# A change to a kernel

A Trainium2 kernel in raw Bass. Each change is traced through the code before it is run; then its result is given, and at the end why.

## The inputs

From the reference program:

~~~python
kernel_name = 'mk_pixart_seq_d4_seqx_r8_343de7'
~~~

The reference program's inputs, by name, type and shape:

~~~text
x: float32 [4, 512, 128]
cond_1024: float32 [4, 128]
ctx_1024: float32 [4, 77, 128]
mask_BxS2_ik0: int32 [4, 77]
mask_BxS2_bf1: bool [4, 77]
mask_SxS_bk0: bool [512, 512]
L0_xcond_W_mod: float32 [128, 768]
L0_xcond_b_mod: float32 [768]
L0_xcond_W_qkv: float32 [128, 384]
L0_xcond_b_qkv: float32 [384]
L0_xcond_W_proj: float32 [128, 128]
L0_xcond_b_proj: float32 [128]
L0_xcond_W_qc: float32 [128, 128]
L0_xcond_b_qc: float32 [128]
L0_xcond_W_kvc: float32 [128, 256]
L0_xcond_b_kvc: float32 [256]
L0_xcond_W_cproj: float32 [128, 128]
L0_xcond_b_cproj: float32 [128]
L0_xcond_W_mlp1: float32 [128, 512]
L0_xcond_b_mlp1: float32 [512]
L0_xcond_W_mlp2: float32 [512, 128]
L0_xcond_b_mlp2: float32 [128]
L1_xcond_w_ada: float32 [128, 1152]
L1_xcond_b_ada: float32 [1152]
L1_xcond_w_qkv: float32 [128, 384]
L1_xcond_b_qkv: float32 [384]
L1_xcond_w_so: float32 [128, 128]
L1_xcond_b_so: float32 [128]
L1_xcond_w_q: float32 [128, 128]
L1_xcond_b_q: float32 [128]
L1_xcond_w_kv: float32 [128, 256]
L1_xcond_b_kv: float32 [256]
L1_xcond_w_co: float32 [128, 128]
L1_xcond_b_co: float32 [128]
L1_xcond_w_m1: float32 [128, 1024]
L1_xcond_b_m1: float32 [1024]
L1_xcond_w_m2: float32 [512, 128]
L1_xcond_b_m2: float32 [128]
L2_xcond_ln1_g: float32 [128]
L2_xcond_ln1_b: float32 [128]
L2_xcond_ln3_g: float32 [128]
L2_xcond_ln3_b: float32 [128]
L2_xcond_ln2_g: float32 [128]
L2_xcond_ln2_b: float32 [128]
L2_xcond_sa_wq: float32 [128, 128]
L2_xcond_sa_bq: float32 [128]
L2_xcond_sa_wk: float32 [128, 128]
L2_xcond_sa_bk: float32 [128]
L2_xcond_sa_wv: float32 [128, 128]
L2_xcond_sa_bv: float32 [128]
L2_xcond_sa_wo: float32 [128, 128]
L2_xcond_sa_bo: float32 [128]
L2_xcond_ca_wq: float32 [128, 128]
L2_xcond_ca_bq: float32 [128]
L2_xcond_ca_wk: float32 [128, 128]
L2_xcond_ca_bk: float32 [128]
L2_xcond_ca_wv: float32 [128, 128]
L2_xcond_ca_bv: float32 [128]
L2_xcond_ca_wo: float32 [128, 128]
L2_xcond_ca_bo: float32 [128]
L2_xcond_tp_w: float32 [128, 384]
L2_xcond_tp_b: float32 [384]
L2_xcond_w1: float32 [128, 512]
L2_xcond_b1: float32 [512]
L2_xcond_w2: float32 [512, 128]
L2_xcond_b2: float32 [128]
L3_xcond_adaLN_W: float32 [128, 1152]
L3_xcond_adaLN_b: float32 [1152]
L3_xcond_norm1_w: float32 [128]
L3_xcond_qkv_W: float32 [128, 384]
L3_xcond_attn_out_W: float32 [128, 128]
L3_xcond_normc_w: float32 [128]
L3_xcond_cq_W: float32 [128, 128]
L3_xcond_ck_W: float32 [128, 128]
L3_xcond_cv_W: float32 [128, 128]
L3_xcond_co_W: float32 [128, 128]
L3_xcond_norm2_w: float32 [128]
L3_xcond_mlp_W1: float32 [128, 512]
L3_xcond_mlp_b1: float32 [512]
L3_xcond_mlp_W2: float32 [512, 128]
L3_xcond_mlp_b2: float32 [128]
~~~

## The kernel

This version passes the check below. Parts that the changes do not touch are left out, as marked.

~~~python
from contextlib import ExitStack
import numpy as np
import concourse.bass as bass
from concourse import mybir
F32 = mybir.dt.float32
BF16 = mybir.dt.bfloat16
I32 = mybir.dt.int32
U8 = mybir.dt.uint8
ALU = mybir.AluOpType
ACT = mybir.ActivationFunctionType
AX_X = mybir.AxisListType.X
P = 128
B, N, C = 4, 512, 128
H, HD = 16, 8
LC = 77
HG = 4
G = H // HG
TT = N // P
VW = 32
SCALE = float(HD) ** -0.5
MASKED = -float(2 ** 100)
TAKEN = -3.0e38
SHIFT, WIN, TOPK = 32, 64, 16
LAYERS = 4
FULL = (0, 2, 3)
PAIRS = ((0, 2), (0, 1), (1, 1), (0, 0), (1, 0), (2, 0))
RUNS = ((0, 1, 2), (1, 2, 1), (3, 3, 0))
STACK_M = 73
STACK = 76
EPS = (1e-6, 1e-6, 1e-5, 1e-5)
NMOD = (6, 9, 3, 9)
HID = 512
WIDTHS = [
# ... lines 34 to 38 left out
COLS = [
# ... lines 40 to 44 left out
ROWS = 6
GATE = [(2, None, 5), (2, 5, 8), (0, 1, 2), (2, 5, 8)]
MODS = [((0, 1), None, (3, 4)), ((0, 1), (3, 4), (6, 7)), (None, None, None), ((0, 1), (3, 4), (6, 7))]
def offsets(widths):
    out, at = [], 0
    for layer in widths:
        here = {}
        for name, w in layer.items():
            here[name] = at
            at += w
        out.append(here)
    return out, at
W_AT, W_ALL = offsets(WIDTHS)
C_AT, C_ALL = offsets(COLS)
class Signal:
    def __init__(self, ctx, nc, name, per, start=0, step=1):
        self.sem = ctx.enter_context(nc.semaphore(name))
        self.name, self.per, self.start, self.step = name, per, start, step
    def value(self, layer, b, k):
        fixed = self.start + B * sum(self.per[:layer]) + k
        if isinstance(b, int):
            return self.step * (fixed + b * self.per[layer])
        return b * (self.step * self.per[layer]) + self.step * fixed
def x_steps(layer):
    attention = G * TT + LAG if layer == 1 else 4 * (G * TT + 1)
    rest = 1 + 3 + 3 + (G * TT + LAG) + 3 + 2 + 5
    return 1 + attention, rest
def y_steps(layer):
    return (2, 3) if layer == 1 else (4 + EARLY, 1 + H * TT - EARLY + 1)
def interleave(nx, ny, places):
    order, done = [], 0
    for i in range(nx):
        while done < ny and places(done) <= i:
            order.append("Y")
            done += 1
        order.append("X")
    return order + ["Y"] * (ny - done)
def body_order(x_layer, y_layer):
    xs = x_steps(x_layer) if x_layer is not None else (0, 0)
    ys = y_steps(y_layer) if y_layer is not None else (0, 0)
    if y_layer == 1:
        places = lambda i: (0, 5)[i], lambda i: 2 + 5 * i
    elif x_layer == 1:
        places = lambda i: (0, 4, 6, 8)[i] if i < 4 else 12 + (i - 4) // 4, lambda i: i
    else:
        places = lambda i: (0, 5, 8, 10)[i] if i < 4 else FIRST_A + (i - 4), \
                 lambda i: 1 + i * LATE_A
    return interleave(xs[0], ys[0], places[0]), interleave(xs[1], ys[1], places[1])
def run(eng, x_stream, y_stream, second_prologue):
    def body(x_at, y_at):
        gx = x_stream(*x_at) if x_at else None
        gy = y_stream(*y_at, x_at) if y_at else None
        for phase in body_order(x_at and x_at[0], y_at and y_at[0]):
            for which in phase:
                next(gx if which == "X" else gy)
        for g in (gx, gy):
            assert g is None or next(g, "end") == "end"
    body(None, (0, 0))
    second_prologue()
    for l in range(LAYERS):
        with eng.Fori(0, B - 1) as b:
            body((l, b), (l, b + 1))
        body((l, B - 1), (l + 1, 0) if l + 1 < LAYERS else None)
EARLY = 42
FIRST_A, LATE_A = 31, 0.7
LAG = 3
ACT_LAG = 2
LOADS = 4
def build(nc, a, out):
    ctx = ExitStack()
    with ctx:
        def sb(name, shape, dt=F32):
            return ctx.enter_context(nc.sbuf_tensor(name, shape, dt))
        def sem(name):
            return ctx.enter_context(nc.semaphore(name))
        x = sb("x", [P, B * N])
        w = sb("w", [P, W_ALL])
        cols = sb("cols", [P, C_ALL])
        rows = sb("rows", [P, LAYERS * ROWS * C])
        ident = sb("ident", [P, P])
        identb = sb("identb", [P, P], BF16)
        headmask = sb("headmask", [P, H])
        winbias = sb("winbias", [P, P], BF16)
# ... lines 128 to 149 left out
        kblk = sb("kblk", [P, H * LC])
        vc = sb("vc", [LC, H * VW])
        stat = sb("stat", [P, TT * 6])
        mv = sb("mv", [P, TT * 2])
# ... lines 154 to 164 left out
        split = sb("split", [P, 2 * 3 * N], BF16)
        vs = sb("vs", [P, TT * H * VW])
        qstack = sb("qstack", [P, H * N], BF16)
        kstack = sb("kstack", [P, H * N], BF16)
        mx = sb("mx", [P, TT * H])
        pt = sb("pt", [P, 2 * HG * N])
        e = sb("e", [P, 4 * HG * P])
        top = sb("top", [P, 2 * HG * 8])
# ... lines 173 to 179 left out
        z, hT = on, oT
        rest = gact[:, 2 * N:4 * N]
        rtmp = gact[:, 0:2 * N]
        msplit = split[0:H, 0:3 * N]
# ... lines 184 to 186 left out
        spick = gact[:, 0:2 * HG * LC]
        smask_u = pt[:, :].bitcast(U8)[:, 0:2 * TT * N]
        winb32 = e[:, 0:P]
        ctok = on[0:LC, :]
# ... lines 191 to 193 left out
        pairs = [ctx.enter_context(nc.psum_tensor(f"ps{i}", [P, 2 * N], F32)) for i in range(4)]
        ps = [pairs[i // 2][:, (i % 2) * N:(i % 2 + 1) * N] for i in range(8)]
        qk_dram = nc.dram_tensor("qk_parts", [2, 3, HD, H * N], BF16, kind="Internal").ap()
        m_dram = nc.dram_tensor("m_parts", [H, 3, N], BF16, kind="Internal").ap()
        def signal(name, per, start=0, step=1):
            return Signal(ctx, nc, name, per, start, step)
# ... lines 200 to 204 left out
        abank_full = signal("abank_full", per["a"])
        abank_read = signal("abank_read", per["a"], start=1)
        pv_done = signal("pv_done", per["pv"])
        obank_read = signal("obank_read", [8] * 4, start=1)
        batch_set = signal("batch_set", [1] * 4)
# ... lines 210 to 220 left out
        part_rest = signal("part_rest", per["pr"])
        part_back = signal("part_back", per["pb"])
        qk_split = signal("qk_split", [2 if l in FULL else 0 for l in range(4)])
        parts_out = signal("parts_out", [6 if l in FULL else 0 for l in range(4)], step=16)
# ... lines 225 to 241 left out
        def wcol(l, name, at=0, n=C):
            o = W_AT[l][name] + at
            return w[:, o:o + n]
        def col(l, name, j=0):
            o = C_AT[l][name] + j
            return cols[:, o:o + 1]
        def rowv(l, j, n=1):
            o = (l * ROWS + j) * C
            return rows[:, o:o + n * C]
        def aff(l, i, which, b):
            o = ((l * 3 + i) * 2 + which) * B
            return affine[:, bass.ds(b + o, 1)]
        def heads(ap, n):
            return ap.rearrange("p (h n) -> p h n", n=n)
        nk_of = {"win": P, "cross": LC, "topk": LC}
        def short_kind(l):
            return "topk" if l == 1 else "cross"
        def wait_apart(eng, sig, value):
            if not isinstance(value, int):
                value = eng.to_reg(value)
            eng.wait_ge(loaded, 16 * N_LOADS)
            eng.wait_ge(sig.sem, value)
        block = ctx.enter_context(nc.Block())
        @block.sync
        def _(sp):
# ... lines 267 to 279 left out
            def stacks(l, b, x_at):
# ... lines 281 to 289 left out
                for part in range(LOADS):
                    if x_at:
                        sp.wait_ge(pv_done.sem, pv_done.value(*x_at, ATT_PV[x_at[0]] * (part + 1) // LOADS))
                    c0, c1 = part * H // LOADS * N, (part + 1) * H // LOADS * N
                    for r0, n, kpart in RUNS:
# ... lines 295 to 318 left out
        def _(pe):
            def modulation(l, bank):
                rhs = condT if l == 3 else scondT
                for j in range(NMOD[l]):
                    mm = pe.matmul(bank[:, j * B:(j + 1) * B], wcol(l, "mod", j * C), rhs[:, :], start=True, stop=True)
                return mm
# ... lines 325 to 340 left out
            def y_stream(l, b, x_at):
                d = [0]
                def ybank():
                    pe.wait_ge(ybank_read.sem, ybank_read.value(l, b, max(d[0] - 1, 0)))
                    d[0] += 1
                    return ps[6 + (d[0] - 1) % 2]
                def filled(mm):
                    mm.then_inc(ybank_full.sem, 1)
                def read_y():
                    pe.wait_ge(ybank_read.sem, ybank_read.value(l, b, d[0]))
                def project(name, s_):
                    bank = ybank()
                    filled(pe.matmul(bank[:, :], wcol(l, name, s_ * C), yhT[:, :], start=True, stop=True))
                yield
                bank = ybank()
# ... lines 356 to 366 left out
                def values():
                    bank = ybank()
                    for t in range(TT):
                        mm = pe.matmul(bank[:, t * C:(t + 1) * C], yhT[:, t * P:(t + 1) * P], wcol(l, "qkv", 2 * C),
                                       start=True, stop=True)
                    filled(mm)
                if l == 1:
                    values()
                    yield
                else:
                    for i in range(H * TT):
# ... lines 378 to 385 left out
                        mm = pe.matmul(bank[:, :], qstack[0:STACK_M, h * N + t * P:h * N + (t + 1) * P],
                                       kstack[0:STACK_M, h * N:(h + 1) * N], start=True, stop=l != 3)
                        if l == 3:
                            mm = pe.matmul(bank[:, :], identb[:, :], smask[:, t * N:(t + 1) * N],
                                           start=False, stop=True)
                        filled(mm)
                        yield
# ... lines 393 to 399 left out
            def x_stream(l, b):
                d, na, pv, o = [0], [0], [0], [0]
                def xbank():
                    pe.wait_ge(xbank_read.sem, xbank_read.value(l, b, max(d[0] - 1, 0)))
                    d[0] += 1
                    return ps[2 + (d[0] - 1) % 2]
                def abank():
                    pe.wait_ge(abank_read.sem, abank_read.value(l, b, max(na[0] - 1, 0)))
                    na[0] += 1
                    return (na[0] - 1) % 2
                def obank():
                    pe.wait_ge(obank_read.sem, obank_read.value(l, b, max(o[0] - 1, 0)))
                    o[0] += 1
                    return ps[4 + (o[0] - 1) % 2]
                def filled(mm):
                    mm.then_inc(xbank_full.sem, 1)
                def read_x():
                    pe.wait_ge(xbank_read.sem, xbank_read.value(l, b, d[0]))
                def norm_T(i):
                    yield
                    bank = xbank()
                    for t in range(TT):
                        pe.wait_ge(z_ready.sem, z_ready.value(l, b, 4 * (i - 1) + t + 1))
                        mm = pe.transpose(bank[:, t * P:(t + 1) * P], z[:, t * P:(t + 1) * P], ident[:, :])
                    filled(mm)
                    yield
                    read_x()
                def out_proj(weight):
# ... lines 428 to 438 left out
                        pe.wait_ge(xbank_read.sem, xbank_read.value(l, b, first_d + t + 1))
                        mm = pe.transpose(bank[:, t * P:(t + 1) * P], on[:, t * P:(t + 1) * P], ident[:, :])
                    filled(mm)
                    yield
                    read_x()
                    bank = xbank()
                    for t in range(TT):
                        mm = pe.matmul(bank[:, t * C:(t + 1) * C], oT[:, t * P:(t + 1) * P], weight,
                                       start=True, stop=True)
                    filled(mm)
                    yield
                def short_attention(kind, n_sub):
                    nk = nk_of[kind]
                    queries = qwin if kind == "win" else qT
                    first_a = na[0]
                    for i in range(G * TT + LAG):
                        if i < G * TT:
                            g, t = divmod(i, TT)
                            q = queries[:, t * P:(t + 1) * P]
                            bank = xbank()
                            if kind == "win":
                                pe.wait_ge(kwin_ready.sem, kwin_ready.value(l, b, i + 1))
                                ks = kwin[:, (i % 2) * HG * P:(i % 2 + 1) * HG * P]
                                pe.matmul(bank[:, :], q, ks, start=True, stop=False)
                                mm = pe.matmul(bank[:, :].rearrange("p (h k) -> p h k", h=HG), identb[:, :],
                                               winbias[:, :].unsqueeze(1).broadcast_to([P, HG, P]),
                                               start=False, stop=True)
                            else:
                                masked = l in (2, 3)
                                mm = pe.matmul(bank[:, 0:HG * LC], q, kblk[:, g * HG * LC:(g + 1) * HG * LC],
                                               start=True, stop=not masked)
                                if masked:
                                    mrow = cmrow[:, bass.ds(b * LC + (l - 2) * B * LC, LC)]
                                    mm = pe.matmul(bank[:, 0:HG * LC].rearrange("p (h k) -> p h k", h=HG),
                                                   onesrow[:, :], mrow.unsqueeze(1).broadcast_to([1, HG, LC]),
                                                   start=False, stop=True)
                            filled(mm)
                        j = i - LAG
                        if j >= 0:
                            g, t = divmod(j, TT)
                            bank = ps[abank()]
                            if kind == "topk":
                                pe.wait_ge(sel_ready.sem, sel_ready.value(l, b, j + 1))
                            else:
                                pe.wait_ge(exp_ready.sem, exp_ready.value(l, b, n_sub + j + 1))
                            for h in range(HG):
                                ein = e[:, (j % 4) * HG * P + h * nk:(j % 4) * HG * P + (h + 1) * nk]
                                mm = pe.transpose(bank[0:nk, h * P:(h + 1) * P], ein, ident[:, :])
                            mm.then_inc(abank_full.sem, 1)
                            if t == TT - 1:
                                ob = obank()
                                pe.wait_ge(abank_read.sem, abank_read.value(l, b, first_a + j + 1))
                                pb = (g % 2) * HG * N
                                if kind == "win":
                                    for tt in range(TT):
                                        for h in range(HG):
                                            mm = pe.matmul(
                                                ob[h * VW:(h + 1) * VW, tt * P:(tt + 1) * P],
                                                vs[:, (tt * H + g * HG + h) * VW:(tt * H + g * HG + h + 1) * VW],
                                                pt[:, pb + h * N + tt * P:pb + h * N + (tt + 1) * P],
                                                start=True, stop=True)
                                else:
                                    for h in range(HG):
                                        mm = pe.matmul(ob[h * VW:(h + 1) * VW, :],
                                                       vc[:, (g * HG + h) * VW:(g * HG + h + 1) * VW],
                                                       pt[0:LC, pb + h * N:pb + (h + 1) * N], start=True, stop=True)
                                mm.then_inc(pv_done.sem, 1)
                                pv[0] += 1
                        yield
                if l != 1:
                    pe.wait_ge(mstack_in.sem, mstack_in.value(l, b, 2))
                yield
                if l == 1:
                    yield from short_attention("win", 0)
                else:
                    n_step = G * TT
                    ob = None
                    for i in range(n_step + 1):
                        j = i - 1
                        for half in range(2):
                            if i < n_step:
                                g, kt = divmod(i, TT)
                                pair = 2 * abank()
                                if i == 0 and half == 1:
                                    read_x()
                                for u in range(2):
                                    h = g * HG + 2 * half + u
                                    mm = pe.matmul(ps[pair + u][:, :],
                                                   kstack[0:STACK, h * N + kt * P:h * N + (kt + 1) * P],
                                                   qstack[0:STACK, h * N:(h + 1) * N], start=True, stop=l != 3)
                                    if l == 3:
                                        mm = pe.matmul(ps[pair + u][:, :], identb[:, :],
                                                       smask[:, (TT + kt) * N:(TT + kt + 1) * N],
                                                       start=False, stop=True)
                                mm.then_inc(abank_full.sem, 1)
                            yield
                            if j >= 0 and half == 1:
                                g, kt = divmod(j, TT)
                                if kt == 0:
                                    ob = obank()
                                pe.wait_ge(abank_read.sem, abank_read.value(l, b, 2 * j + 2))
                                for h in range(HG):
                                    hh = g * HG + h
                                    mm = pe.matmul(ob[h * VW:(h + 1) * VW, :],
                                                   vs[:, (kt * H + hh) * VW:(kt * H + hh + 1) * VW],
                                                   pt[:, (j % 2) * HG * N + h * N:(j % 2) * HG * N + (h + 1) * N],
                                                   start=kt == 0, stop=kt == TT - 1)
                                mm.then_inc(pv_done.sem, 1)
                                pv[0] += 1
                            yield
                pe.wait_ge(batch_set.sem, batch_set.value(l, b, 1))
                bank = xbank()
                for i, chunk in enumerate(GATE[l]):
                    if chunk is not None:
                        mm = pe.matmul(bank[:, i * C:(i + 1) * C], condB[:, :], wcol(l, "mod", chunk * C),
                                       start=True, stop=True)
                filled(mm)
                bank = xbank()
                pe.matmul(bank[:, 0:LC], wcol(l, "kvc"), ctxb[:, :], start=True, stop=True)
                filled(pe.matmul(bank[0:LC, P:2 * P], ctxb[:, :], wcol(l, "kvc", C), start=True, stop=True))
                yield
                pe.wait_ge(gated.sem, gated.value(l, b, 1))
                yield from out_proj(wproj[:, :])
                yield from norm_T(1)
                bank = xbank()
                filled(pe.matmul(bank[:, :], wcol(l, "qc"), hT[:, :], start=True, stop=True))
                yield
                read_x()
# ... lines 567 to 570 left out
                yield from norm_T(2)
                first_a = na[0]
                for c in range(4):
                    bank = ps[abank()]
                    pe.matmul(bank[:, :], wcol(l, "m1", c * C), hT[:, :], start=True, stop=True)\
                      .then_inc(abank_full.sem, 1)
                    if l == 1:
                        bank = xbank()
                        filled(pe.matmul(bank[:, :], wcol(l, "m1", HID + c * C), hT[:, :], start=True, stop=True))
                    yield
                if l == 1:
                    read_x()
                else:
                    pe.wait_ge(abank_read.sem, abank_read.value(l, b, first_a + 4))
                pe.wait_ge(gated.sem, gated.value(l, b, 3))
                bank = xbank()
# ... lines 587 to 593 left out
                check_count("a", l, na[0])
                check_count("pv", l, pv[0])
            run(pe, x_stream, y_stream, second_prologue)
        @block.scalar
        def _(act):
            first = W_AT[0]["proj"]
            act.dma_start(w[:, 0:first], a["w"][:, 0:first]).then_inc(loaded_first, 16)
            for l in range(LAYERS):
                lo = W_AT[l]["mod"]
                hi = lo + sum(WIDTHS[l].values())
                lo = max(lo, first)
                act.dma_start(w[:, lo:hi], a["w"][:, lo:hi]).then_inc(loaded_w[l], 16)
            act.wait_ge(loaded_first, 16 * N_FIRST)
            act.activation(scondT[:, :], condT[:, :], ACT.Silu).then_inc(silu_done, 1)
            def second_prologue():
                act.wait_ge(loaded, 16 * N_LOADS)
                act.wait_ge(vstep.sem, NPRO_V)
            act.sem_inc(abank_read.sem, 1)
            act.sem_inc(obank_read.sem, 1)
            act.sem_inc(xbank_read.sem, 1)
            def x_stream(l, b):
                na, pv, o = [0], [0], [0]
                def full():
                    na[0] += 1
                    act.wait_ge(abank_full.sem, abank_full.value(l, b, na[0]))
                    return (na[0] - 1) % 2
                def copy_out(rolled):
                    g = o[0] % G
                    bank = ps[4 + o[0] % 2]
                    o[0] += 1
                    act.wait_ge(pv_done.sem, pv_done.value(l, b, pv[0]))
                    if rolled:
                        act.activation(oe[:, g * N:g * N + SHIFT], bank[:, N - SHIFT:N], ACT.Copy)
                        act.activation(oe[:, g * N + SHIFT:(g + 1) * N], bank[:, 0:N - SHIFT], ACT.Copy)\
                           .then_inc(obank_read.sem, 1)
                    else:
                        act.activation(oe[:, g * N:(g + 1) * N], bank[:, :], ACT.Copy).then_inc(obank_read.sem, 1)
                def short_attention(kind, n_sub):
                    nk = nk_of[kind]
                    for i in range(G * TT + LAG):
                        if i < G * TT:
                            act.wait_ge(xbank_read.sem, xbank_read.value(l, b, FIRST_D[kind][l] + i + 1))
                            ein = e[:, (i % 4) * HG * P:(i % 4) * HG * P + HG * nk]
                            act.activation(ein, ein, ACT.Exp, scale=SCALE).then_inc(exp_ready.sem, 1)
                        j = i - ACT_LAG
                        if 0 <= j < G * TT:
                            g, t = divmod(j, TT)
                            bank = ps[full()]
                            if t == 0 and pv[0] >= 2:
                                act.wait_ge(pv_done.sem, pv_done.value(l, b, pv[0] - 1))
                            pb = (g % 2) * HG * N
                            dst = pt[0:nk, pb:pb + HG * N].rearrange("k (h q) -> k h q", h=HG)[:, :, t * P:(t + 1) * P]
                            act.activation(dst, bank[0:nk, :].rearrange("k (h q) -> k h q", h=HG), ACT.Copy)\
                               .then_inc(abank_read.sem, 1)
                            if t == TT - 1:
                                pv[0] += 1
                                copy_out(kind == "win")
                        yield
                yield
                if l == 1:
                    yield from short_attention("win", 0)
                else:
                    for i in range(G * TT + 1):
                        if 2 <= i < G * TT:
                            act.wait_ge(pv_done.sem, pv_done.value(l, b, i - 1))
                        for half in range(2):
                            if i < G * TT:
                                pair = full()
                                o_p = (i % 2) * HG * N + half * 2 * N
                                act.activation(pt[:, o_p:o_p + 2 * N], pairs[pair][:, :], ACT.Exp, scale=SCALE)\
                                   .then_inc(abank_read.sem, 1)
                            yield
                            if half == 1 and i > 0 and i % TT == 0:
                                pv[0] = i
                                copy_out(False)
                            yield
                for _ in range(7):
# ... lines 671 to 674 left out
                for c in range(4):
                    bank = ps[full()]
                    act.activation(gact[:, c * N:(c + 1) * N], bank[:, :], MLP_ACT[l],
                                   bias=col(l, "m1", c)).then_inc(abank_read.sem, 1)
                    yield
                yield
            def y_stream(l, b, x_at):
                for _ in range(sum(y_steps(l))):
                    yield
            run(act, x_stream, y_stream, second_prologue)
        @block.gpsimd
        def _(pool):
            pool.memset(neghalf[:, :], -0.5).then_inc(pool_step.sem, 1)
            pool.wait_ge(pool_step.sem, 1)
            def second_prologue():
                pool.wait_ge(loaded, 16 * N_LOADS)
                pool.wait_ge(vstep.sem, CTX_VAR)
                pool.tensor_scalar(veps[0:LC, :], mv[0:LC, 1:2 * B:2], EPS[0], None, ALU.add).then_inc(pool_step.sem, 1)
                pool.wait_ge(pool_step.sem, 2)
                pool.tensor_tensor(rstd[0:LC, :], veps[0:LC, :], neghalf[0:LC, :], ALU.pow).then_inc(ctx_rstd, 1)
                for l in range(LAYERS):
                    pool.wait_ge(loaded_w[l], 16)
            def y_stream(l, b, x_at):
# ... lines 698 to 704 left out
                for s_ in range(2):
                    if l != 1:
                        sp3 = [split[:, (s_ * 3 + i) * N:(s_ * 3 + i + 1) * N] for i in range(3)]
                        r_s = rest[:, s_ * N:(s_ + 1) * N]
                        if l == 3:
                            pool.wait_ge(ybank_read.sem, ybank_read.value(l, b, 3 + 2 * s_))
# ... lines 711 to 721 left out
                for _ in range(sum(y_steps(l)) - 4):
                    yield
                check_count("pb", l, npb[0])
                check_count("pr", l, npr[0])
            def x_stream(l, b):
                def inverse_root(i):
                    wait_apart(pool, var_ready, var_ready.value(l, b, i))
                    pool.tensor_scalar(veps[:, :], mv[:, 1:2 * TT:2], EPS[l], None, ALU.add).then_inc(pool_step.sem, 1)
                    pool.wait_ge(pool_step.sem, pool_step.value(l, b, i))
                    pool.tensor_tensor(rstd[:, :], veps[:, :], neghalf[:, :], ALU.pow).then_inc(rstd_ready.sem, 1)
                def add_bias(i):
                    pool.wait_ge(gated.sem, gated.value(l, b, i + 1))
                    if i == 0:
                        wait_apart(pool, yz_ready, yz_ready.value(l, b, 4))
                    else:
                        wait_apart(pool, z_ready, z_ready.value(l, b, 4 * i))
                    xs = x[:, bass.ds(b * N, N)].rearrange("p (t c) -> p t c", t=TT)
                    pool.tensor_tensor(xs, xs, bias3[:, i * C:(i + 1) * C].unsqueeze(1).broadcast_to([P, TT, C]),
                                       ALU.add).then_inc(xbias.sem, 1)
                yield
                if l == 1:
                    for i in range(G * TT + LAG):
                        if i < G * TT:
                            g, t = divmod(i, TT)
                            if i >= 2:
                                pool.wait_ge(xbank_full.sem, xbank_full.value(l, b, FIRST_D["win"][1] + i - 1))
                            ks = kwin[:, (i % 2) * HG * P:(i % 2 + 1) * HG * P]
                            pool.tensor_tensor(ks.rearrange("p (h k) -> p h k", h=HG),
                                               kT[:, t * P:(t + 1) * P].unsqueeze(1).broadcast_to([P, HG, P]),
                                               headmask[:, g * HG:(g + 1) * HG].unsqueeze(2).broadcast_to([P, HG, P]),
                                               ALU.mult).then_inc(kwin_ready.sem, 1)
                        yield
                else:
                    for _ in range(4 * (G * TT + 1)):
                        yield
                first_d = 16 if l == 1 else 0
                wait_apart(pool, xbank_read, xbank_read.value(l, b, first_d + 1))
# ... lines 759 to 773 left out
                        last = pool.tensor_tensor(bias3[:, i * C:(i + 1) * C], rowv(l, i), g3, ALU.mult)
                    last.then_inc(gated.sem, 1)
                    if i == 0:
                        add_bias(0)
                        pool.wait_ge(xbank_read.sem, xbank_read.value(l, b, first_d + 2))
                        pool.tensor_tensor(kblk[:, :].rearrange("p (h k) -> p h k", h=H),
                                           kcT[:, :].unsqueeze(1).broadcast_to([P, H, LC]),
                                           headmask[:, :].unsqueeze(2).broadcast_to([P, H, LC]), ALU.mult)\
                            .then_inc(kblk_ready.sem, 1)
                yield
                for _ in range(3):
                    yield
                inverse_root(1)
                add_bias(1)
                yield
                for _ in range(2 + G * TT + LAG + 3):
                    yield
                inverse_root(2)
                add_bias(2)
                yield
                for _ in range(1 + 5):
                    yield
            run(pool, x_stream, y_stream, second_prologue)
        @block.vector
        def _(dve):
            n = [0]
            def pstep(ins):
                n[0] += 1
                ins.then_inc(vstep.sem, 1)
                dve.wait_ge(vstep.sem, n[0])
            dve.memset(ones16[:, :], 1.0)
# ... lines 805 to 808 left out
            dve.memset(kstack[64:96, :], 1.0)
            dve.memset(vs[:, :], 0.0)
            dve.memset(vc[:, :], 0.0)
            pstep(dve.memset(modc[:, :], 0.0))
            dve.memset(vs[:, :].rearrange("p (h n) -> p h n", n=VW)[:, :, HD], 1.0)
            dve.memset(affine[:, :], 0.0)
            def norms(l, bank=None, full=None, read=None):
# ... lines 816 to 872 left out
            def xtile(b, t, nt=1):
                return x[:, bass.ds(b * N + t * C, nt * C)]
            def affine_T(l, b, i, bank, dst):
                sc, sh = aff(l, i, 0, b), aff(l, i, 1, b)
                if l == 1 and i == 0:
                    dve.tensor_scalar(dst[:, N - SHIFT:N], bank[:, 0:SHIFT], sc, sh, ALU.mult, ALU.add)
                    return dve.tensor_scalar(dst[:, 0:N - SHIFT], bank[:, SHIFT:N], sc, sh, ALU.mult, ALU.add)
                return dve.tensor_scalar(dst[:, :], bank[:, :], sc, sh, ALU.mult, ALU.add)
            def y_stream(l, b, x_at):
                d, nv, npr, npb = [0], [0], [0], [0]
                def step(ins, separate=False):
                    nv[0] += 1
                    ins.then_inc(yvstep.sem, 1)
                    if separate:
                        wait_apart(dve, yvstep, yvstep.value(l, b, nv[0]))
                    else:
                        dve.wait_ge(yvstep.sem, yvstep.value(l, b, nv[0]))
                def full():
                    d[0] += 1
                    dve.wait_ge(ybank_full.sem, ybank_full.value(l, b, d[0]))
                    return ps[6 + (d[0] - 1) % 2]
                def done(ins):
                    ins.then_inc(ybank_read.sem, 1)
# ... lines 896 to 911 left out
                for s_ in range(2):
                    if l == 1:
                        bank = full()
                        if x_at and x_at[0] == 1:
                            dve.wait_ge(pv_done.sem, pv_done.value(*x_at, ATT_PV[1]))
                        done(dve.tensor_scalar((qwin, kT)[s_][:, :], bank[:, :], col(l, "qkv", s_), None, ALU.add))
                        yield
                        continue
                    sp3 = [split[:, (s_ * 3 + i) * N:(s_ * 3 + i + 1) * N] for i in range(3)]
                    r_s = rest[:, s_ * N:(s_ + 1) * N]
                    if l == 3:
                        qf = (qT, kT)[s_][:, :]
# ... lines 924 to 943 left out
                def values():
                    bank = full()
                    if x_at:
                        dve.wait_ge(pv_done.sem, pv_done.value(*x_at, ATT_PV[x_at[0]]))
                    done(dve.tensor_copy(vs[:, :].rearrange("p (t h n) -> p t h n", t=TT, n=VW)[:, :, :, 0:HD],
                                         bank[:, :].rearrange("p (t h n) -> p t h n", t=TT, n=HD)))
                if l == 1:
# ... lines 951 to 973 left out
            def x_stream(l, b):
                d, nv = [0], [0]
                def step(ins, separate=False):
                    nv[0] += 1
                    ins.then_inc(vstep.sem, 1)
                    if separate:
                        wait_apart(dve, vstep, vstep.value(l, b, nv[0]))
                    else:
                        dve.wait_ge(vstep.sem, vstep.value(l, b, nv[0]))
                def full():
                    d[0] += 1
                    dve.wait_ge(xbank_full.sem, xbank_full.value(l, b, d[0]))
                    return ps[2 + (d[0] - 1) % 2]
                def done(ins):
                    ins.then_inc(xbank_read.sem, 1)
                def norm_T(i):
                    for t in range(TT):
                        ins = dve.bn_stats(stat[:, t * 6:(t + 1) * 6], xtile(b, t))
                    step(ins, True)
                    for t in range(TT):
                        ins = dve.bn_aggr(mv[:, 2 * t:2 * t + 2], stat[:, t * 6:(t + 1) * 6])
# ... lines 995 to 1003 left out
                def out_proj(i, vbias):
                    for t in range(TT):
                        bank = full()
                        o4 = bank[:, :].rearrange("p (h n) -> p h n", n=VW)
                        rd = rden[:, t * H:(t + 1) * H]
                        step(dve.reciprocal(rd, o4[:, :, HD]))
# ... lines 1010 to 1013 left out
                    if vbias is None:
                        done(dve.tensor_copy(oT[:, :], bank[:, :]))
                    else:
                        done(dve.tensor_scalar(oT[:, :], bank[:, :], vbias, None, ALU.add))
                    yield
                    residual(i)
                    yield
                def residual(i):
                    bank = full()
                    dve.wait_ge(xbias.sem, xbias.value(l, b, i + 1))
                    done(dve.tensor_tensor(xtile(b, 0, TT), bank[:, :], xtile(b, 0, TT), ALU.add))
                    wait_apart(dve, xbank_read, xbank_read.value(l, b, d[0]))
                def short_attention(kind, n_sub, first_a):
                    nk = nk_of[kind]
                    assert d[0] == FIRST_D[kind][l], (kind, l, d[0])
                    for i in range(G * TT + LAG):
                        if i < G * TT:
                            bank = full()
                            s4 = bank[:, 0:HG * nk].rearrange("p (h k) -> p h k", h=HG)
                            e4 = e[:, (i % 4) * HG * P:(i % 4) * HG * P + HG * nk].rearrange("p (h k) -> p h k", h=HG)
                            if kind == "topk":
                                sr = srow[:, (i % 2) * HG * LC:(i % 2 + 1) * HG * LC]
                                sp_ = spick[:, (i % 2) * HG * LC:(i % 2 + 1) * HG * LC]
                                tp = top[:, (i % 2) * HG * 8:(i % 2 + 1) * HG * 8]
                                step(dve.tensor_copy(sr, bank[:, 0:HG * LC]), True)
                                for rnd in range(TOPK // 8):
                                    src = sr if rnd == 0 else sp_
                                    best = tp if rnd == 0 else top2[:, :]
                                    for h in range(HG):
                                        ins = dve.max(best[:, h * 8:(h + 1) * 8], src[:, h * LC:(h + 1) * LC])
                                    step(ins, True)
                                    for h in range(HG):
                                        ins = dve.match_replace(sp_[:, h * LC:(h + 1) * LC], best[:, h * 8:(h + 1) * 8],
                                                                src[:, h * LC:(h + 1) * LC], TAKEN)
                                    step(ins, True)
                                m4 = tp[:, 0:HG * 8:8]
                            else:
                                m4 = mxs[:, (i % 4) * HG:(i % 4 + 1) * HG]
                                step(dve.tensor_reduce(m4, s4, AX_X, ALU.max))
                            if i >= 4:
                                dve.wait_ge(abank_full.sem, abank_full.value(l, b, first_a + i - 3))
                            done(dve.tensor_tensor(e4, s4, m4.unsqueeze(2).broadcast_to([P, HG, nk]), ALU.subtract))
                        j = i - 1
                        if kind == "topk" and 0 <= j < G * TT:
                            dve.wait_ge(exp_ready.sem, exp_ready.value(l, b, n_sub + j + 1))
                            ej = e[:, (j % 4) * HG * P:(j % 4) * HG * P + HG * nk]
                            dve.scalar_tensor_tensor(out=ej, in0=spick[:, (j % 2) * HG * LC:(j % 2 + 1) * HG * LC],
                                                     scalar=TAKEN, in1=ej, op0=ALU.is_le, op1=ALU.mult)\
                               .then_inc(sel_ready.sem, 1)
                        yield
                yield
                if l == 1:
                    yield from short_attention("win", 0, 0)
                    first_a = 16
                else:
                    for _ in range(4 * (G * TT + 1)):
                        yield
                    first_a = 32
                src = condT if l == 3 else scondT
                dve.tensor_copy(condB[:, :], src[:, bass.ds(b, 1)].broadcast_to([P, P]))
# ... lines 1074 to 1084 left out
                else:
                    dve.tensor_scalar(kcT[:, :], bank[:, 0:LC], col(l, "kvc", 0), None, ALU.add)
                v3 = vc[:, :].rearrange("p (h n) -> p h n", n=VW)
                src = bank[0:LC, P:2 * P].rearrange("p (h n) -> p h n", n=HD)
                if l == 2:
# ... lines 1090 to 1103 left out
                yield
                yield from short_attention(short_kind(l), 16 if l == 1 else 0, first_a)
                first_a += 16
                yield from out_proj(1, None if l == 3 else col(l, "kvc", 1))
                yield from norm_T(2)
                for c in range(4):
                    if l == 1:
                        bank = full()
                        dve.wait_ge(abank_read.sem, abank_read.value(l, b, first_a + c + 1))
                        gc = gact[:, c * N:(c + 1) * N]
                        done(dve.scalar_tensor_tensor(out=gc, in0=bank[:, :], scalar=col(l, "m1", 4 + c), in1=gc,
# ... lines 1115 to 1121 left out
MLP_ACT = [ACT.Gelu_apprx_tanh, ACT.Silu, ACT.Gelu, ACT.Gelu_apprx_tanh]
N_FIRST = 5
N_LOADS = 12
NPRO_D = 1
CTX_VAR = 6
CTX_NORM = 7
NPRO_V = 18
PER = {
    "yd": [69, 4, 69, 71],
    "xd": [34, 54, 34, 34],
    "a": [52, 36, 52, 52],
    "pv": [20, 8, 20, 20],
    "pr": [2, 0, 2, 4],
    "pb": [0, 0, 0, 4],
    "sub": [16, 32, 16, 16],
    "v": [26, 106, 26, 26],
    "yv": [5, 1, 5, 3],
}
ATT_PV = [16, 4, 16, 16]
FIRST_D = {"win": {1: 0}, "topk": {1: 26}, "cross": {0: 10, 2: 10, 3: 10}}
def check_count(name, layer, n):
    if PER[name][layer] != n: print("COUNT", name, layer, n, PER[name][layer], flush=True)
NAMES = [
# ... lines 1145 to 1151 left out
COL_NAMES = [
# ... lines 1153 to 1158 left out
ROW_NAMES = [("b_proj", "b_cproj", "b_mlp2"), ("b_so", "b_co", "b_m2"), ("sa_bo", "ca_bo", "b2"), (None, None, "mlp_b2")]
GATE_ROWS = ["b_mod", "b_ada", "tp_b", "adaLN_b"]
def lay_out(inputs):
    def get(l, names):
        names = (names,) if isinstance(names, str) else names
        return [np.asarray(inputs[f"L{l}_xcond_{n}"]) for n in names]
# ... lines 1165 to 1187 left out
    cos = np.tile(np.cos(emb).T, (H, 2)).astype(np.float32)
    sin = np.tile((np.sin(emb) * sign).T, (H, 2)).astype(np.float32)
    win = np.arange(P) // WIN
# ... lines 1191 to 1212 left out
def kernel(**inputs):
# ... lines 1214 to 1217 left out
    for name, v in lay_out(inputs).items():
        v = np.ascontiguousarray(v)
        arrays[f"in_{name}"] = v
        args[name] = nc.dram_tensor(f"in_{name}", v.shape, mybir.dt.from_np(v.dtype), kind="ExternalInput").ap()
    out = nc.dram_tensor("out_x", (P, B * N), F32, kind="ExternalOutput").ap()
# ... lines 1223 to 1227 left out
~~~

## The check

Each version is built for the chip and then run in the instruction-level simulator with its race detector on. The run must end, and the outputs must be finite and agree with the reference within bounds. A version can fail by a data race, a semaphore race, a deadlock, NaN or inf, wrong values, a read of memory that it has not written, or a refusal by the build. The simulator fills memory that was never written with NaN and refuses most reads of bytes that still belong to an earlier tile. The race detector takes semaphore waits and drains, with what follows from them, as order. Queue order serves between TensorE's matmuls and transposes, except in the row-tile case below; on another engine it does not order a compute instruction's write after an earlier compute instruction's read, whatever the distance. It also counts as data races, when nothing orders them, two engines on one PSUM bank and 32-partition quadrant, reads included; two matmuls from different row tiles of one tiling mode into one bank and quadrant; and two Pool instructions in which different Q7 cores both read or both write the same 16 partitions, the cores being counted from each operand's start partition. A wait on an engine's compute instruction covers its earlier compute instructions. Most reads of SBUF or PSUM bytes last written under another tensor's name are refused, padding included.

## Change 1, to the kernel above

~~~diff
--- before.py
+++ after.py
@@ -66,8 +66,8 @@
             return self.step * (fixed + b * self.per[layer])
         return b * (self.step * self.per[layer]) + self.step * fixed
 def x_steps(layer):
-    attention = G * TT + LAG if layer == 1 else 4 * (G * TT + 1)
-    rest = 1 + 3 + 3 + (G * TT + LAG) + 3 + 2 + 5
+    attention = G * TT + TAIL + 1 if layer == 1 else 4 * (G * TT + 1)
+    rest = 1 + 3 + 3 + (G * TT + TAIL + 1) + 3 + 2 + 5
     return 1 + attention, rest
 def y_steps(layer):
     return (2, 3) if layer == 1 else (4 + EARLY, 1 + H * TT - EARLY + 1)
@@ -109,6 +109,7 @@
 FIRST_A, LATE_A = 31, 0.7
 LAG = 3
 ACT_LAG = 2
+TAIL = LAG + 1
 LOADS = 4
 def build(nc, a, out):
     ctx = ExitStack()
@@ -451,7 +452,7 @@
                     nk = nk_of[kind]
                     queries = qwin if kind == "win" else qT
                     first_a = na[0]
-                    for i in range(G * TT + LAG):
+                    for i in range(G * TT + TAIL + 1):
                         if i < G * TT:
                             g, t = divmod(i, TT)
                             q = queries[:, t * P:(t + 1) * P]
@@ -485,25 +486,27 @@
                                 ein = e[:, (j % 4) * HG * P + h * nk:(j % 4) * HG * P + (h + 1) * nk]
                                 mm = pe.transpose(bank[0:nk, h * P:(h + 1) * P], ein, ident[:, :])
                             mm.then_inc(abank_full.sem, 1)
-                            if t == TT - 1:
-                                ob = obank()
-                                pe.wait_ge(abank_read.sem, abank_read.value(l, b, first_a + j + 1))
-                                pb = (g % 2) * HG * N
-                                if kind == "win":
-                                    for tt in range(TT):
-                                        for h in range(HG):
-                                            mm = pe.matmul(
-                                                ob[h * VW:(h + 1) * VW, tt * P:(tt + 1) * P],
-                                                vs[:, (tt * H + g * HG + h) * VW:(tt * H + g * HG + h + 1) * VW],
-                                                pt[:, pb + h * N + tt * P:pb + h * N + (tt + 1) * P],
-                                                start=True, stop=True)
-                                else:
+                        j = i - TAIL
+                        if j >= 0 and j % TT == TT - 1:
+                            g = j // TT
+                            ob = obank()
+                            pe.wait_ge(abank_read.sem, abank_read.value(l, b, first_a + j + 1))
+                            pb = (g % 2) * HG * N
+                            if kind == "win":
+                                for tt in range(TT):
                                     for h in range(HG):
-                                        mm = pe.matmul(ob[h * VW:(h + 1) * VW, :],
-                                                       vc[:, (g * HG + h) * VW:(g * HG + h + 1) * VW],
-                                                       pt[0:LC, pb + h * N:pb + (h + 1) * N], start=True, stop=True)
-                                mm.then_inc(pv_done.sem, 1)
-                                pv[0] += 1
+                                        mm = pe.matmul(
+                                            ob[h * VW:(h + 1) * VW, tt * P:(tt + 1) * P],
+                                            vs[:, (tt * H + g * HG + h) * VW:(tt * H + g * HG + h + 1) * VW],
+                                            pt[:, pb + h * N + tt * P:pb + h * N + (tt + 1) * P],
+                                            start=True, stop=True)
+                            else:
+                                for h in range(HG):
+                                    mm = pe.matmul(ob[h * VW:(h + 1) * VW, :],
+                                                   vc[:, (g * HG + h) * VW:(g * HG + h + 1) * VW],
+                                                   pt[0:LC, pb + h * N:pb + (h + 1) * N], start=True, stop=True)
+                            mm.then_inc(pv_done.sem, 1)
+                            pv[0] += 1
                         yield
                 if l != 1:
                     pe.wait_ge(mstack_in.sem, mstack_in.value(l, b, 2))
@@ -630,7 +633,8 @@
                         act.activation(oe[:, g * N:(g + 1) * N], bank[:, :], ACT.Copy).then_inc(obank_read.sem, 1)
                 def short_attention(kind, n_sub):
                     nk = nk_of[kind]
-                    for i in range(G * TT + LAG):
+                    first_pv = pv[0]
+                    for i in range(G * TT + TAIL + 1):
                         if i < G * TT:
                             act.wait_ge(xbank_read.sem, xbank_read.value(l, b, FIRST_D[kind][l] + i + 1))
                             ein = e[:, (i % 4) * HG * P:(i % 4) * HG * P + HG * nk]
@@ -639,15 +643,16 @@
                         if 0 <= j < G * TT:
                             g, t = divmod(j, TT)
                             bank = ps[full()]
-                            if t == 0 and pv[0] >= 2:
-                                act.wait_ge(pv_done.sem, pv_done.value(l, b, pv[0] - 1))
+                            if t == 0 and g >= 2:
+                                act.wait_ge(pv_done.sem, pv_done.value(l, b, first_pv + g - 1))
                             pb = (g % 2) * HG * N
                             dst = pt[0:nk, pb:pb + HG * N].rearrange("k (h q) -> k h q", h=HG)[:, :, t * P:(t + 1) * P]
                             act.activation(dst, bank[0:nk, :].rearrange("k (h q) -> k h q", h=HG), ACT.Copy)\
                                .then_inc(abank_read.sem, 1)
-                            if t == TT - 1:
-                                pv[0] += 1
-                                copy_out(kind == "win")
+                        j = i - TAIL
+                        if j >= 0 and j % TT == TT - 1:
+                            pv[0] += 1
+                            copy_out(kind == "win")
                         yield
                 yield
                 if l == 1:
@@ -740,7 +745,7 @@
                                        ALU.add).then_inc(xbias.sem, 1)
                 yield
                 if l == 1:
-                    for i in range(G * TT + LAG):
+                    for i in range(G * TT + TAIL + 1):
                         if i < G * TT:
                             g, t = divmod(i, TT)
                             if i >= 2:
@@ -786,7 +791,7 @@
                 inverse_root(1)
                 add_bias(1)
                 yield
-                for _ in range(2 + G * TT + LAG + 3):
+                for _ in range(2 + G * TT + TAIL + 1 + 3):
                     yield
                 inverse_root(2)
                 add_bias(2)
@@ -1026,7 +1031,7 @@
                 def short_attention(kind, n_sub, first_a):
                     nk = nk_of[kind]
                     assert d[0] == FIRST_D[kind][l], (kind, l, d[0])
-                    for i in range(G * TT + LAG):
+                    for i in range(G * TT + TAIL + 1):
                         if i < G * TT:
                             bank = full()
                             s4 = bank[:, 0:HG * nk].rearrange("p (h k) -> p h k", h=HG)
~~~

### Trace

1. The diff, in order.
 - `x_steps`: both short-attention lengths go from `G * TT + LAG` = 19 to `G * TT + TAIL + 1` = 21 steps.
 - `TAIL = LAG + 1` = 4 is a new constant.
 - PE `short_attention`: the range becomes 21.
 - PE: the PV block moves out of the transpose branch to `j = i - TAIL`. It touches ps4/ps5, `pt`, `vs`/`vc`, `obank_read`, `abank_read` and `pv_done`.
 - ACT `short_attention`: the range becomes 21 and `first_pv` is added. The `pt` reuse wait now uses `g >= 2` and `first_pv + g - 1`, and `copy_out` moves to `i - TAIL`.
 - Pool: the window loop becomes 21 trips, and the idle count before `inverse_root(2)` becomes 2+21+3.
 - DVE `short_attention`: the range becomes 21.

2. Do the generators still agree on yields? `x_steps(0)` gives (1+68, 1+3+3+21+3+2+5 = 38), and `x_steps(1)` gives (1+21, 38). PE, ACT and DVE each yield once per trip of `range(21)`. Pool's window loop also yields 21 times, and its rest section has `range(2 + G * TT + TAIL + 1 + 3)` = 26, up from 24. All grow by two, so `assert g is None or next(g, "end") == "end"` sees the same balance as before. Parts of `x_stream` are left out, but no hunk touches them. Closed.

3. Does the longer x list disturb the y interleave? For `x_layer == 1`, `places` reaches 12 + (45-4)//4 = 22, beyond the last index 21, so the remainder is appended by `["Y"] * (ny - done)`. PE, ACT, Pool and DVE call the same `body_order`, so their orders match.

4. The ACT `pt` reuse wait. In layer 0 the long attention ends with `pv[0] = i` = 16, so `first_pv` = 16.
 - g=0 and g=1 no longer wait. Is the older PV still reading `pt`? The last `copy_out(False)` of long attention waits `pv_done` at 16, which covers all 16 PV groups. ACT executed that wait earlier. Closed.
 - g=2 (i=10, t=0) waits for 16+2-1 = 17, the PV of g=0, which used the same half `(g % 2)`.
 - g=3 (i=14) waits for 18, the PV of g=1.
 - Layer 1 topk: `first_pv` = 4, and the last window `copy_out` waited for `pv_done` 4. Same result.

5. The moved PV block. i=7 gives j=3 and g=0: `obank()`, then a wait for `abank_read` first_a+4. ACT makes that copy at i=5 (i - ACT_LAG = 3). The other groups fall at i=11 (j=7), i=15 (j=11) and i=19 (j=15). ACT's `copy_out` runs at the same trips 7, 11, 15 and 19, waiting `pv_done` 17, 18, 19 and 20. ACT at i=7 first waits for the transposes of j=5, which PE issues at i=8. PE at i=8 needs only older `xbank_read` and `abank_read` counts, so no cycle forms there. The bank order `4 + o % 2` matches on both sides.

6. DVE trips. `if i < G * TT` and `0 <= j < G * TT` both guard the work, so trips 19 and 20 only yield. ACT's exp is guarded by `i < G * TT` and its copy by `0 <= j < G * TT`. Pool's window work is guarded by `i < G * TT`.

7. The PE transposes. The lines outside the hunks are `j = i - LAG` and `if j >= 0:`, with no upper bound. The old range 19 made the last trip i=18, j=15. The new range runs i=19 and i=20. Does the transpose branch then run past j=15?
 - First trips: i=0..2 have j<0; i=3 has j=0.
 - Middle: i=10 has j=7 and waits for `exp_ready` n_sub+8.
 - i=18: j=15 waits for n_sub+16, the last exp of this attention.
 - i=19: j=16, `divmod(16, 4)` = (4, 0), and the branch is entered. i=20: j=17 is entered too.

8. What does PE wait for at i=19 in layer 0, batch 0? `abank()` has na = 32+16 = 48 and asks `abank_read` for 47, which ACT reaches. Then `pe.wait_ge(exp_ready.sem, exp_ready.value(l, b, n_sub + j + 1))` with n_sub = 0 asks for exponential number 17. `PER["sub"][0]` is 16. ACT increments `exp_ready` only at `act.activation(ein, ein, ACT.Exp, scale=SCALE).then_inc(exp_ready.sem, 1)`, guarded by i<16, so batch 0 of layer 0 supplies exactly 16. The signal's definition is left out, but a start offset would shift the wait and the initial value together, as in the passing use at j=15. The PE call site passing `n_sub` is also left out; DVE passes `16 if l == 1 else 0`, and PER's 16 agrees.

9. Could a later producer satisfy number 17? It is the first short-attention exp of batch 1. ACT would need `xbank_read` counts there, raised by DVE after `xbank_full` from PE matmuls of batch 1. Those PE instructions stand behind this wait in PE's own stream. Before that, ACT at its i=19 runs `copy_out`, waiting for `pv_done` 20. The PV of g=3 is in PE's trip i=19, after the transpose branch, so it also stands behind the blocked wait. ACT stops there, and DVE stops in `out_proj` or at its next `full()`. The cycle is PE waits ACT, ACT waits PE.

10. Does something fail before that? `check_count("a", ...)` would see 32+18+4 = 54 against 52, but it only prints. The extra `e` slices `(j % 4)` stay in bounds, so the build has no complaint. The trips before i=19 issue the same accesses with the waits checked in steps 4 and 5, so no race comes earlier. The extra transposes never execute.

11. Later places: the window attention of layer 1 has the same overrun, asking for 17 while exponentials 17 to 32 belong to the topk part behind PE. Topk would overrun `sel_ready` similarly. Layer 0 stops first.

12. Weighing: the moved PV, the `pt` reuse wait and the yield counts hold. The unguarded `if j >= 0:` at i=19 is certain on every schedule and blocks PE in the first batch of layer 0. The forecast is a deadlock.

Verdict before the run: it deadlocks (chance of passing: 2 in 100).

### Result

The version deadlocked.

~~~text
DeadlockException: Deadlock detected!
simulate(): machine quiescent with 16 timeline(s) still parked — deadlock:
  Core 0: PE waits for ACT, ACT waits for PE.
  The program has branches, so an instruction said to be still to come may never run.
  Core 0: PE is stuck at I-1556 (Matmult, kernel.py:487): exp_ready (Sem131) is 16 and must be >= 17. ACT I-7553 (Activation, kernel.py:641) adds 1 on each pass of its loop, and ACT is stuck in that loop at I-7695; 159 more instructions would add to it.
  Core 0: ACT is stuck at I-7695 (Activation, kernel.py:633): pv_done (Sem106) is 19 and must be >= 20. PE I-716 (Matmult, kernel.py:545) adds 1 on each pass of its 
~~~

## Trying a fix

Steps 7 to 9 already found this: PE's unguarded `if j >= 0:` enters a transpose for j=16, hence `exp_ready` 16 against 17. ACT's `pv_done` 19 against 20 is the last PV, behind it; the message is cut there. The branch needs G * TT as upper bound.

~~~diff
--- before.py
+++ after.py
@@ -476,5 +476,5 @@
                             filled(mm)
                         j = i - LAG
-                        if j >= 0:
+                        if 0 <= j < G * TT:
                             g, t = divmod(j, TT)
                             bank = ps[abank()]
~~~

Trips 19 and 20 transpose nothing, so PE reaches the PV of j=15, `pv_done` gets its twentieth count, and `na` returns to 52 and 36. Window and topk share the branch. The other engines are already bounded. The remaining risk is the later PV against the stack loads that overlap layer 1: heads 0, 4 and 8 are scored after trips 10, 14 and 18, while PV runs at 7, 11 and 15, so that should hold. Chance of passing: 93 in 100.

The patched version passed the check.

The run confirms that with the bound all the waits are met and the outputs agree; the patched version was not run on a chip. The patch cures the fault and gives up no part of the change, and since window and topk share the branch, no other place needs mending. The forecast's match of heads to trips rests in part on left-out y lines. The pass fits it but does not test it alone.

## Why change 1 failed

The rule comes from the code: a wait whose only increments lie behind another engine's wait for work that itself stands behind this one never ends. Before the change, `range(G * TT + LAG)` ended j at 15, so the trip count was the bound that `if j >= 0:` lacked. A chip would hang as well, because the semaphore counts are in the program; the Trainium skill's page "Debugging Trainium Hangs" names unsatisfiable semaphore waits as a usual cause.

The trace in hindsight. The trace's forecast of a deadlock was right. Step 7 decided it by running i = 19 through the unguarded branch; steps 8 and 9 gave the counts. One reason is incomplete: step 5 says that PE at i=8 needs only older `xbank_read` and `abank_read` counts, but its transposes of j=5 also wait for `exp_ready` number `n_sub + 6` (for topk, `sel_ready` number 6). ACT makes that exponential at its trip 5, and DVE makes that selection at its trip 6. In the window kind the scores at i=8 also wait for `kwin_ready` number 9, for which Pool needs only the scores of trip 6. So the conclusion of step 5 stands. Step 8 rested on two left-out places, the definition of `exp_ready` and the PE call site that passes `n_sub`; the message fits its reading. The layer 1 overruns of step 11 never ran, since layer 0 stops first; the same guard covers both kinds, and the patched version passed.

To carry over. When a software-pipelined loop gets extra trips for a new later stage, check every existing stage in it for an upper bound, because the old trip count may have been the only thing that stopped a stage guarded by `if j >= 0:`.
